# A change to a kernel

A Trainium2 kernel in raw Bass. Each change is traced through the code before it is run; then its result is given, and at the end why.

## The inputs

From the reference program:

~~~python
kernel_name = 'mk_dlrm_tower_d1_rec_r8_5bc315'
~~~

The reference program's inputs, by name, type and shape:

~~~text
r_dense_features: float32 [512, 128]
ids: int32 [512, 26]
tbl_0: float32 [12500, 128]
tbl_1: float32 [1000, 128]
tbl_2: float32 [1250, 128]
tbl_3: float32 [12500, 128]
tbl_4: float32 [125000, 128]
tbl_5: float32 [1250, 128]
tbl_6: float32 [12500, 128]
tbl_7: float32 [12500, 128]
tbl_8: float32 [1250, 128]
tbl_9: float32 [1000, 128]
tbl_10: float32 [1000, 128]
tbl_11: float32 [1000, 128]
tbl_12: float32 [1250, 128]
tbl_13: float32 [1250, 128]
tbl_14: float32 [1250, 128]
tbl_15: float32 [1000, 128]
tbl_16: float32 [1250, 128]
tbl_17: float32 [12500, 128]
tbl_18: float32 [1250, 128]
tbl_19: float32 [1250, 128]
tbl_20: float32 [1250, 128]
tbl_21: float32 [1000, 128]
tbl_22: float32 [1000, 128]
tbl_23: float32 [1250, 128]
tbl_24: float32 [1250, 128]
tbl_25: float32 [1000, 128]
W_top1: float32 [607, 512]
b_top1: float32 [512]
W_top2: float32 [512, 256]
b_top2: float32 [256]
W_top3: float32 [256, 1]
~~~

## The kernel

This version passes the check below. Parts that the changes do not touch are left out, as marked.

~~~python
import concourse.bass as bass
from concourse import mybir
from contextlib import ExitStack
F32 = mybir.dt.float32
F32R = mybir.dt.float32r
I32 = mybir.dt.int32
ACT = mybir.ActivationFunctionType
ALU = mybir.AluOpType
P = 128
B = 512
TILES = B // P
ROWS = [12500, 1000, 1250, 12500, 125000, 1250, 12500, 12500, 1250, 1000, 1000, 1000, 1250,
        1250, 1250, 1000, 1250, 12500, 1250, 1250, 1250, 1000, 1000, 1250, 1250, 1000]
NTAB = len(ROWS)
NF = NTAB + 1
SLOTS = 32
ONE_HOT = [1, 9, 10, 11, 2, 15, 5, 21, 22, 25]
GATHERED = [f for f in range(NTAB) if f not in ONE_HOT]
KP = P
CHUNKS = [-(-ROWS[f] // P) for f in ONE_HOT]
MAXC = max(CHUNKS)
CHUNK0 = [sum(CHUNKS[:i]) for i in range(len(ONE_HOT) + 1)]
NOH, NG = len(ONE_HOT), len(GATHERED)
SLOT_FEATURE = [0] + [f + 1 for f in GATHERED] + [f + 1 for f in ONE_HOT]
GROUPS_AHEAD = 5
UNIT = 32
NCK = B // UNIT
FIRST = 16
PER_GATHER = P // UNIT
GROUP = NG // PER_GATHER
assert FIRST == NG and FIRST // GROUP * UNIT == P
assert GROUP * PER_GATHER == NG and NG * UNIT == B
NG_COL = NF
QUADS = P // 32
Q = P // QUADS
CHUNK_Q = 8
NCH = Q // CHUNK_Q
CUT = 14
BAND, WRAP = 14, 13
NPAIRS = (NF - CUT) * BAND + (CUT - 1) * WRAP
ONE_AT = NPAIRS
KT, KR = 3, -(-(NPAIRS + 1) // 3)
NBAND = KT * KR
WRAP_AT = (NF - CUT) * BAND
assert NPAIRS == NF * (NF - 1) // 2 and KR <= WRAP_AT
def band_pair(n):
    if n < WRAP_AT:
        r, e = divmod(n, BAND)
        return CUT + r, CUT + r - BAND + e
    if n < NPAIRS:
        r, e = divmod(n - WRAP_AT, WRAP)
        return divmod((NF + 1) * r + BAND + 1 + e, NF)
    return None
HALVES, HB = 2, B // 2
# ... lines 55 to 57 left out
OH_RING, IDS_RING, RAW_RING = 8, 4, 3
WARM_UP = 9
def pair_rows_of_w1():
    rows, seen = [], set()
# ... lines 62 to 72 left out
BIAS_ROW = ONE_AT // KR * P + ONE_AT % KR
ACT_CHUNK = [(i, c) for i in range(NOH) for c in ((3, 6) if i % 2 else (4,) if CHUNKS[i] > 8 else (5,))]
DVE_CHUNK = [(i, c) for i in range(NOH) for c in range(CHUNKS[i]) if (i, c) not in ACT_CHUNK]
def chunks_made(chunks, i):
    return len([k for k in chunks if k[0] <= i])
PIECES = [[(0, 4), (4, CHUNKS[0])]] + [[(0, c)] for c in CHUNKS[1:]]
LO_PIECES = [PIECES[0]] + [[(0, 4), (4, 7), (7, 10)] if c > 8 else [(0, 3), (3, 6), (6, 8)] for c in CHUNKS[1:]]
assert all(p[-1][1] == c for p, c in zip(LO_PIECES, CHUNKS))
def pieces_split(pieces, i, c=None):
    return sum(len(p) for p in pieces[:i]) + len([p for p in pieces[i] if c is None or p[0] <= c])
AFTER_TABLE = {2: 0, 3: 1, 4: 2, 5: 3, 7: 4, 9: 5}
W_PIECES = {i: [] for i in range(NOH)}
W_PIECES.update({9: list(range(7))})
W_LOADS = sum(len(k) for k in W_PIECES.values()) + 2
LOOK_ORDER = [("dense",)] + [("group", c) for c in AFTER_TABLE.values()]
LOOK_ORDER += [("group", 6), ("group", 7), ("group", 8), ("turn", 0), ("group", 9), ("group", 10), ("turn", 1)]
LOOK_ORDER += [("group", 11), ("group", 12), ("layer2", 0), ("group", 13), ("turn", 2)]
LOOK_ORDER += [("group", 14), ("group", 15), ("h1", 2), ("group", 16)]
LOOK = {what: n for n, what in enumerate(LOOK_ORDER)}
assert [k[1] for k in LOOK_ORDER if k[0] == "group"] == list(range(NCK + 1))
def look_on_act(what):
    return what[0] == "group"
LOOK_ACT = [w for w in LOOK_ORDER if look_on_act(w)]
LOOK_DVE = [w for w in LOOK_ORDER if not look_on_act(w)]
LATE_ORDER = [("table", i) for i in range(NOH)]
LATE_ORDER += [("layer1", 0, 0), ("layer1", 0, 1), ("rows", 2), ("rows", 3), ("rows", 4)]
LATE = {what: n for n, what in enumerate(LATE_ORDER)}
def late_on_act(what):
    return what[0] == "table" or what in (("rows", 2), ("rows", 4))
LATE_ACT = [w for w in LATE_ORDER if late_on_act(w)]
LATE_DVE = [w for w in LATE_ORDER if not late_on_act(w)]
LO_ROW = 32
def build(nc, dense, ids_rows_first, ids_rows, ids_bcast, gathered, padded, w1, w2, b2, w3, out):
    with ExitStack() as ctx:
        def sb(name, shape, dt=F32):
            return ctx.enter_context(nc.sbuf_tensor(name, shape, dt))
        def sem(name):
            return ctx.enter_context(nc.semaphore(name))
        idx_first = sb("idx_first", [P, FIRST], I32)
        idx_parts = sb("idx_parts", [P, 2, NCK * GROUP - FIRST], I32)
        idx = sb("idx", [P, NCK * GROUP], I32)
        ids = sb("ids", [P, IDS_RING, B], I32)
        row0 = {c: sb(f"row_of_partition_{c}", [P, c]) for c in sorted(set(CHUNKS))}
        x_rows = sb("x_rows", [P, TILES, P])
        e_rows = sb("e_rows", [P, GROUPS_AHEAD, GROUP, P])
        table = sb("table", [P, RAW_RING, MAXC, P])
        table_hi = sb("table_hi", [P, 2, MAXC, P], F32R)
        table_lo = sb("table_lo", [P, 2, MAXC, P], F32R)
        onehot = sb("onehot", [P, OH_RING, B], F32R)
        distance = sb("distance", [P, 2, B])
        eT = sb("eT", [P, B, SLOTS])
        x_hi = sb("x_hi", [P, B], F32R)
        x_lo = sb("x_lo", [P, B], F32R)
        dots = sb("dots", [P, 2, NG_COL, Q])
        flip_flat = sb("flip", [P, NG_COL * Q + BAND])
# ... lines 128 to 136 left out
        w2_raw = sb("w2_raw", [P, N1, H2])
        w2_hi = sb("w2_hi", [P, N1, H2], F32R)
        w2_lo = onehot[:, 4:6, :].rearrange("p a (k n) -> p (a k) n", n=H2)
        w3_sb = sb("w3_sb", [P, H2])
        b2_sb = sb("b2_sb", [LO_ROW + 1, H2])
        b2_rows = sb("b2_rows", [P, H2], F32R)
        bias_rows = sb("bias_rows", [P, P], F32R)
        h1_hi = onehot[:, 0:2, :].rearrange("p a (k b) -> p (a k) b", b=HB)
        h1_lo = onehot[:, 2:4, :].rearrange("p a (k b) -> p (a k) b", b=HB)
        h1_rows = x_rows[:, :, :].rearrange("p t d -> p (t d)")
        y = sb("y", [P, TILES])
        ident = sb("ident", [P, P])
        one_col = sb("one_col", [P, P])
        look = ctx.enter_context(nc.psum_tensor("look", [P, 2, B], F32))
        gram = ctx.enter_context(nc.psum_tensor("gram", [P, 2, CHUNK_Q, P], F32))
        late = ctx.enter_context(nc.psum_tensor("late", [P, 2, B], F32))
        idx_first_in = sem("idx_first_in")
        idx_in = sem("idx_in")
        ids_in = [sem(f"ids_in{k}") for k in range(IDS_RING)]
        table0_in = [sem(f"table0_in{k}") for k in range(2)]
        table_in = [sem(f"table_in{k}") for k in range(RAW_RING)]
        x_in = sem("x_in")
# ... lines 159 to 162 left out
        ident_ready = sem("ident_ready")
# ... lines 164 to 171 left out
        band_ready = sem("band_ready")
        band_one = sem("band_one")
        act_warm = sem("act_warm")
        onehot_act = sem("onehot_act")
        onehot_dve = sem("onehot_dve")
        onehot_used = sem("onehot_used")
        look_full = sem("look_full")
        look_act = sem("look_act")
        look_dve = sem("look_dve")
        x_hi_ready = sem("x_hi_ready")
        w_sum = sem("w_sum")
        bias_zero = sem("bias_zero")
        w_hi = sem("w_hi")
        w_lo = sem("w_lo")
        gram_full = sem("gram_full")
        dots_act = sem("dots_act")
        dots_dve = sem("dots_dve")
        late_full = sem("late_full")
        late_act = sem("late_act")
        late_dve = sem("late_dve")
# ... lines 192 to 202 left out
        def wait_look_done(eng, what):
            if look_on_act(what):
                eng.wait_ge(look_act, LOOK_ACT.index(what) + 1)
            else:
                eng.wait_ge(look_dve, LOOK_DVE.index(what) + 1)
        def wait_look_full(eng, what):
            eng.wait_ge(look_full, LOOK[what] + 1)
        def wait_late_done(eng, what):
            if late_on_act(what):
                eng.wait_ge(late_act, LATE_ACT.index(what) + 1)
            else:
                eng.wait_ge(late_dve, LATE_DVE.index(what) + 1)
        def wait_late_full(eng, what):
            eng.wait_ge(late_full, LATE[what] + 1)
        def wait_onehot_free(eng, free):
            if free < 0:
                return
            k = max(a for a in range(NOH) if CHUNK0[a] <= free)
            if free == CHUNK0[k + 1] - 1:
                wait_late_full(eng, ("table", k))
            else:
                eng.wait_ge(onehot_used, free + 1 - k)
        @block.sync
        def _(sp):
            def load_table(i):
                c = CHUNKS[i]
                if i >= RAW_RING:
                    sp.wait_ge(lo_ready, pieces_split(LO_PIECES, i - RAW_RING))
                sp.dma_start(table[0:KP, i % RAW_RING, 0:c, :],
                             padded[i].rearrange("(p c) d -> p c d", c=c)).then_inc(table_in[i % RAW_RING], 16)
            def load_ids(i):
                if i >= IDS_RING:
                    sp.wait_ge(onehot_dve, chunks_made(DVE_CHUNK, i - IDS_RING))
                    sp.wait_ge(onehot_act, chunks_made(ACT_CHUNK, i - IDS_RING))
                sp.dma_start(ids[:, i % IDS_RING, :], ids_bcast[ONE_HOT[i]:ONE_HOT[i] + 1, :].to_broadcast([P, B])
                             ).then_inc(ids_in[i % IDS_RING], 16)
            def load_w(k):
                if k <= K1:
                    sp.dma_start(w1_raw[:, k, :], w1[:, k, :]).then_inc(w_in, 16)
                else:
                    sp.dma_start(w2_raw[:, 2 * (k - K1 - 1):2 * (k - K1), :],
                                 w2[:, 2 * (k - K1 - 1):2 * (k - K1), :]).then_inc(w_in, 16)
            sp.dma_start(table[0:KP, 0, 0:PIECES[0][0][1], :], padded[0].rearrange(
                "(p c) d -> p c d", c=CHUNKS[0])[:, 0:PIECES[0][0][1], :]).then_inc(table0_in[0], 16)
            load_ids(0)
            load_ids(1)
            load_table(1)
            load_ids(2)
            sp.dma_start(idx_parts[:, :, :], ids_rows).then_inc(idx_in, 16)
            for i in range(2, NOH):
                load_table(i)
                if i == 2:
                    sp.dma_start(x_rows[:, :, :], dense.rearrange("(t p) d -> p t d", p=P)).then_inc(x_in, 16)
                if i + 1 < NOH:
                    load_ids(i + 1)
                for k in W_PIECES[i]:
                    load_w(k)
            sp.dma_start(b2_sb[:, :], b2.to_broadcast([LO_ROW + 1, H2])).then_inc(w_in, 16)
            sp.dma_start(w3_sb[:, :], w3.to_broadcast([P, H2])).then_inc(w_in, 16)
            sp.wait_ge(y_ready, TILES - 1)
            sp.dma_start(out, y[:, :]).then_inc(y_out, 16)
            sp.wait_ge(y_out, 16)
        @block.gpsimd
        def _(pool):
            for c in sorted(row0):
                pool.iota(row0[c][:, :], pattern=[[1, c]], base=0, channel_multiplier=c,
                          allow_small_or_imprecise_dtypes=True).then_inc(row0_ready, 1)
            pool.memset(one_col[:, :], 1.0).then_inc(ident_ready, 1)
            pool.wait_ge(ident_ready, 1)
            pool.affine_select(out=ident[:, :], in_=one_col[:, :], compare_op=ALU.is_equal, fill=0.0,
                               base=0, pattern=[[-1, P]], channel_multiplier=1).then_inc(ident_ready, 1)
            pool.wait_ge(idx_first_in, 16)
            for n in range(FIRST):
# ... lines 276 to 280 left out
            for c in range(FIRST // GROUP, NCK):
                if c >= GROUPS_AHEAD:
                    wait_look_full(pool, ("group", c - GROUPS_AHEAD))
                if c * GROUP == FIRST:
                    pool.wait_ge(idx_ready, 1)
# ... lines 286 to 292 left out
        def h1_bank(n):
            if n == 2:
                return look[:, LOOK["h1", n] % 2, :]
            q = CHUNK_Q // 2 if n == 3 else 0
            return gram[:, 4 - n, q:q + N1, :].rearrange("b q n -> b (q n)")
        def straight_pairs():
            return flip_flat[:, CUT * Q:CUT * Q + (NF - CUT) * (Q + 1)].rearrange("p (g e) -> p g e", e=Q + 1)[:, :, 0:BAND]
        def wrapped_pairs():
            return flat[:, BAND + 1:].rearrange("p (g e) -> p g e", e=NF + 1)[:, :, 0:WRAP]
        def rows_for_wrap():
            return flat[:, 0:CUT * NF].rearrange("p (g f) -> p g f", f=NF), flip[:, 0:CUT, 0:NF]
        def band_part(t, start, count, width):
            return band[:, t % 2, start:start + count * width].rearrange("p (g e) -> p g e", e=width)
        def last_turned_bank(k):
            return gram[0:KR, 0 if k == 1 else 1, CHUNK_Q // 2 if k == 2 else 0, :]
        def late_layer2(t):
            if t == 1:
                return gram[:, 0, CHUNK_Q // 2:CHUNK_Q // 2 + H2 // P, :].rearrange("b q n -> b (q n)")
            return look[:, LOOK[("group", NCK) if t == 2 else ("h1", 2)] % 2, 0:H2]
        @block.tensor
        def _(pe):
            def look_bank(what):
                n = LOOK[what]
                if n >= 2:
                    wait_look_done(pe, LOOK_ORDER[n - 2])
                return look[:, n % 2, :]
            def late_bank(what):
                n = LATE[what]
                if n >= 2:
                    wait_late_done(pe, LATE_ORDER[n - 2])
                return late[:, n % 2, :]
            def turn_dense():
                pe.wait_ge(ident_ready, 2)
                pe.wait_ge(x_in, 16)
                bank = look_bank(("dense",))
                for t in range(TILES):
                    last = pe.transpose(bank[:, t * P:(t + 1) * P], x_rows[:, t, :], ident[:, :])
                last.then_inc(look_full, 1)
            def one_hot_product(i):
                bank = late_bank(("table", i))
                for c in range(CHUNKS[i]):
                    if c in [a for a, _ in PIECES[i]]:
                        pe.wait_ge(hi_ready, pieces_split(PIECES, i, c))
                    if c in [a for a, _ in LO_PIECES[i]]:
                        pe.wait_ge(lo_ready, pieces_split(LO_PIECES, i, c))
                    if (i, c) in ACT_CHUNK:
                        pe.wait_ge(onehot_act, ACT_CHUNK.index((i, c)) + 1)
                    else:
                        pe.wait_ge(onehot_dve, DVE_CHUNK.index((i, c)) + 1)
                    hot = onehot[0:KP, (CHUNK0[i] + c) % OH_RING, :]
                    pe.matmul(bank, table_hi[0:KP, i % 2, c, :], hot, start=c == 0, stop=False)
                    last = pe.matmul(bank, table_lo[0:KP, i % 2, c, :], hot, start=False, stop=c == CHUNKS[i] - 1)
                    if c < CHUNKS[i] - 1:
                        last.then_inc(onehot_used, 1)
                last.then_inc(late_full, 1)
            def turn_group(c):
                bank = look_bank(("group", c))
                for k in range(GROUP):
                    n = c * GROUP + k
                    pe.wait_ge(gather_in[n % len(gather_in)], 16 * (n // len(gather_in) + 1))
                    last = pe.transpose(bank[:, k * P:(k + 1) * P], e_rows[:, c % GROUPS_AHEAD, k, :], ident[:, :])
                last.then_inc(look_full, 1)
            def turn_last(half):
                bank = look_bank(("group", NCK - 1 + half))
                for k in range(2):
                    n = (NCK - 1) * GROUP + 2 * half + k
                    pe.wait_ge(gather_in[n % len(gather_in)], 16 * (n // len(gather_in) + 1))
                    last = pe.transpose(bank[:, k * P:(k + 1) * P],
                                        e_rows[:, (NCK - 1) % GROUPS_AHEAD, 2 * half + k, :], ident[:, :])
                last.then_inc(look_full, 1)
            def gram_chunk(n, quads=range(CHUNK_Q)):
                if n == 0:
                    wait_late_done(pe, ("table", NOH - 1))
                    wait_look_done(pe, ("dense",))
                    pe.wait_ge(pads_ready, 1)
                wait_look_done(pe, ("group", max(n, FIRST // GROUP - 1) if quads[0] == 0 else n + 1))
                if n >= 2:
                    pe.wait_ge(dots_act, n - 1)
                    pe.wait_ge(dots_dve, n - 1)
                for q in quads:
                    for j in range(QUADS):
                        b = n * UNIT + q * QUADS + j
                        last = pe.matmul(gram[j * SLOTS:(j + 1) * SLOTS, n % 2, q, 0:NG_COL], eT[:, b, :],
                                         eT[:, b, 0:NG_COL], start=True, stop=True)
                last.then_inc(gram_full, 1)
            def turn_pairs(t):
                bank = look_bank(("turn", t))
                pe.wait_ge(band_ready, 2 * (t + 1))
                for k in range(KT):
                    last = pe.transpose(bank[0:KR, k * P:(k + 1) * P], band[:, t % 2, k * KR:(k + 1) * KR], ident[:, :])
                last.then_inc(look_full, 1)
            def turn_last_pairs(k):
                pe.wait_ge(dots_act, NCK)
                pe.wait_ge(dots_dve, NCK)
                pe.wait_ge(band_ready, 2 * (TILES - 1) + 1)
                if k:
                    pe.wait_ge(band_act, 1)
                pe.transpose(last_turned_bank(k), band[:, (TILES - 1) % 2, k * KR:(k + 1) * KR],
                             ident[:, :]).then_inc(pairs_turned, 1)
            def layer1_out(bank, n):
                return bank[:, (n % 2) * HB:(n % 2 + 1) * HB]
            def layer1_dense(h):
                if h == 0:
                    pe.wait_ge(w_hi, K1)
                    pe.wait_ge(w_lo, K1)
                cols = slice(h * HB, (h + 1) * HB)
                for i in range(2):
                    bank = late_bank(("layer1", h, i))
                    for n in (2 * i, 2 * i + 1):
                        o, rows = layer1_out(bank, n), slice(n * P, (n + 1) * P)
                        pe.matmul(o, w1_hi[:, KT, rows], x_hi[:, cols], start=n % 2 == 0, stop=False,
                                  skip_group_check=True)
                        pe.matmul(o, w1_lo[:, KT, rows], x_hi[:, cols], start=False, stop=False,
                                  skip_group_check=True)
                        pe.matmul(o, w1_hi[:, KT, rows], x_lo[:, cols], start=False, stop=False,
                                  skip_group_check=True)
            def layer1_pairs(h):
                def products(i, weights, pairs, last_of_bank):
                    bank = late[:, LATE["layer1", h, i] % 2, :]
                    for n in (2 * i, 2 * i + 1):
                        rows = slice(n * P, (n + 1) * P)
                        for k in range(KT):
                            for w in weights:
                                last = pe.matmul(layer1_out(bank, n), w[0:KR, k, rows], pairs[0:KR, k, :], start=False,
                                                 stop=last_of_bank and k == KT - 1, skip_group_check=True)
                    return last
# ... lines 419 to 425 left out
            def layer2_bank(t):
                if t == 0:
                    return look[:, LOOK["layer2", t] % 2, 0:H2]
                return late_layer2(t)
            def layer2_bias(t):
                if t == 0:
                    look_bank(("layer2", t))
                elif t == 1:
                    pe.wait_ge(dots_act, NCK - 1)
                    pe.wait_ge(dots_dve, NCK - 1)
                else:
                    wait_look_done(pe, ("group", NCK) if t == 2 else ("h1", 2))
                pe.matmul(layer2_bank(t), bias_rows[:, :], b2_rows[:, :], start=True, stop=False)
            def layer2_step(t, k, stop):
                rows = slice(t % 2 * P, (t % 2 + 1) * P)
                pe.matmul(layer2_bank(t), h1_hi[:, k, rows], w2_hi[:, k, :], start=False, stop=False)
                pe.matmul(layer2_bank(t), h1_lo[:, k, rows], w2_hi[:, k, :], start=False, stop=False)
                return pe.matmul(layer2_bank(t), h1_hi[:, k, rows], w2_lo[:, k, :], start=False, stop=stop)
            def layer2_first_half(t):
                if t == 0:
                    pe.wait_ge(w_hi, K1 + N1 + 1)
                    pe.wait_ge(w_lo, K1 + N1 + 1)
                    wait_late_done(pe, ("layer1", 0, 1))
                layer2_bias(t)
                for k in range(N1):
                    last = layer2_step(t, k, k == N1 - 1)
                last.then_inc(look_full if t == 0 else last_full, 1)
            def rows_products(t, bank, weights, units, start=False, stop=False):
                cols, pair_cols = slice(t * P, (t + 1) * P), slice(t % 2 * P, (t % 2 + 1) * P)
                for side, w, k in weights:
                    if k == KT:
                        left = (x_hi, x_lo)[side][:, cols]
                        right = w[:, KT, units]
                    else:
                        left = (pT_hi, pT_lo)[side][0:KR, k, pair_cols]
                        right = w[0:KR, k, units]
                    last = pe.matmul(bank, left, right, start=start, stop=stop)
                    start = False
                return last
            DENSE = [(0, w1_hi, KT), (0, w1_lo, KT), (1, w1_hi, KT)]
            def layer1_rows_2():
                bank = late_bank(("rows", 2))
                units = slice(0, H1)
                rows_products(2, bank, DENSE, units, start=True)
                pe.wait_ge(pT_hi_ready, 3)
                for k in range(KT):
                    rows_products(2, bank, [(0, w1_hi, k), (0, w1_lo, k)], units)
                wait_look_done(pe, ("turn", 2))
                rows_products(2, bank, [(1, w1_hi, k) for k in range(KT - 1)], units)
                rows_products(2, bank, [(1, w1_hi, KT - 1)], units, stop=True).then_inc(late_full, 1)
            def rows_3(n):
                return late[:, LATE["rows", n] % 2, 0:H1 // 2], slice(H1 // 2, H1) if n == 3 else slice(0, H1 // 2)
            def layer1_rows_3_dense():
                for n in (3, 4):
                    late_bank(("rows", n))
                    bank, units = rows_3(n)
                    rows_products(3, bank, DENSE, units, start=True)
            def layer1_rows_3(k, n):
                bank, units = rows_3(n)
                if k < KT:
                    pe.wait_ge(pT_hi_ready, 3 + k + 1)
                    rows_products(3, bank, [(0, w1_hi, k), (0, w1_lo, k)], units)
                else:
                    pe.wait_ge(pT_lo_ready, KT)
                    rows_products(3, bank, [(1, w1_hi, j) for j in range(KT - 1)], units)
                    rows_products(3, bank, [(1, w1_hi, KT - 1)], units, stop=True).then_inc(late_full, 1)
            def turn_h1(n, ks):
                if n == 2:
                    look_bank(("h1", n))
                bank = h1_bank(n)
                wait_late_done(pe, ("rows", n))
                for k in ks:
                    last = pe.transpose(bank[:, k * P:(k + 1) * P], h1_rows[:, k * P:(k + 1) * P], ident[:, :])
                last.then_inc(look_full if n == 2 else h1_last_full, 1)
            def layer2_rows_2_high(ks):
                rows = slice(0, P)
                if ks[0] == 0:
                    layer2_bias(2)
                    pe.wait_ge(h1_hi_ready, 3)
                for k in ks:
                    pe.matmul(layer2_bank(2), h1_hi[:, k, rows], w2_hi[:, k, :], start=False, stop=False)
                    pe.matmul(layer2_bank(2), h1_hi[:, k, rows], w2_lo[:, k, :], start=False, stop=False)
            def layer2_rows_2_low(ks):
                wait_look_done(pe, ("h1", 2))
                for k in ks:
                    last = pe.matmul(layer2_bank(2), h1_lo[:, k, 0:P], w2_hi[:, k, :], start=False, stop=k == N1 - 1)
                if ks[-1] == N1 - 1:
                    last.then_inc(third_full, 1)
            def layer2_rows_3():
                t = TILES - 1
                rows = slice(t % 2 * P, (t % 2 + 1) * P)
                for n, ks in ((3, (2, 3)), (4, (0, 1))):
# ... lines 518 to 522 left out
                    for k in ks:
                        last = pe.matmul(layer2_bank(t), h1_lo[:, k, rows], w2_hi[:, k, :], start=False,
                                         stop=n == 4 and k == ks[-1])
                last.then_inc(last_full, 1)
            pe.wait_ge(ident_ready, 2)
            for _ in range(WARM_UP):
                pe.matmul(gram[:, 0, 0, :], ident[:, :], ident[:, :], start=True, stop=True)
            for i in range(NOH):
                one_hot_product(i)
                if i in AFTER_TABLE:
                    turn_group(AFTER_TABLE[i])
                if i == 1:
                    turn_dense()
            turn_group(6)
            gram_chunk(0)
            gram_chunk(1)
            gram_chunk(2)
            turn_group(7)
            gram_chunk(3)
            gram_chunk(4)
            turn_group(8)
            gram_chunk(5)
            turn_pairs(0)
            gram_chunk(6)
# ... lines 547 to 561 left out
            turn_pairs(2)
            gram_chunk(13)
            turn_group(14)
            layer1_rows_2()
            turn_last(0)
            gram_chunk(14)
            turn_h1(2, range(N1))
            turn_last(1)
            gram_chunk(15, range(CHUNK_Q // 2))
            gram_chunk(15, range(CHUNK_Q // 2, CHUNK_Q))
            layer1_rows_3_dense()
            layer2_first_half(1)
            layer2_rows_2_high((0, 1))
            turn_last_pairs(0)
            layer2_rows_2_high((2,))
            turn_last_pairs(1)
            turn_last_pairs(2)
            layer2_rows_2_high((3,))
            layer1_rows_3(0, 3)
# ... lines 581 to 592 left out
            layer2_rows_3()
        def dots_copy(copy, n, half):
            t, c = divmod(n, NCH)
            a, b = half * CHUNK_Q // 2, (half + 1) * CHUNK_Q // 2
            return copy(dots[:, t % 2, :, c * CHUNK_Q + a:c * CHUNK_Q + b],
                        gram[:, n % 2, a:b, 0:NG_COL].rearrange("f q g -> f g q"))
        def turned(t):
            cols = slice(t % 2 * P, (t % 2 + 1) * P)
            src = look[0:KR, LOOK["turn", t] % 2, 0:KT * P].rearrange("p (k j q) -> p k j q", k=KT, j=QUADS)
            return [src] + [x[0:KR, :, cols].rearrange("p k (q j) -> p k j q", j=QUADS) for x in (pT_hi, pT_lo)]
        def last_turned(k):
            return last_turned_bank(k).rearrange("p (j q) -> p j q", j=QUADS)
        def w_piece(k):
            if k < K1:
                return w1_raw[:, k, :], w1_hi[:, k, :], w1_lo[:, k, :]
            return w2_raw[:, k - K1, :], w2_hi[:, k - K1, :], w2_lo[:, k - K1, :]
        @block.scalar
        def _(act):
            def copy(dst, src):
                return act.activation(dst, src, ACT.Copy)
            def split_hi(i):
                if i >= 2:
                    wait_late_full(act, ("table", i - 2))
                for k, (a, c) in enumerate(PIECES[i]):
                    if i == 0:
                        act.wait_ge(table0_in[k], 16)
                    else:
                        act.wait_ge(table_in[i % RAW_RING], 16 * len([j for j in range(1, i + 1) if j % RAW_RING == i % RAW_RING]))
                    copy(table_hi[0:KP, i % 2, a:c, :], table[0:KP, i % RAW_RING, a:c, :]).then_inc(hi_ready, 1)
            def one_hot(i, c):
                n = ACT_CHUNK.index((i, c))
                free = CHUNK0[i] + c - OH_RING
                act.activation(distance[0:KP, n % 2, :], ids[0:KP, i % IDS_RING, :], ACT.Abs,
                               bias=row0[CHUNKS[i]][0:KP, c:c + 1], scale=-1.0).then_inc(distance_ready, 1)
                wait_onehot_free(act, free)
                act.wait_ge(distance_ready, n + 1)
                act.activation(onehot[0:KP, (free + OH_RING) % OH_RING, :], distance[0:KP, n % 2, :], ACT.Relu,
                               bias=1.0, scale=-1.0).then_inc(onehot_act, 1)
            def table_copy(i):
                wait_late_full(act, ("table", i))
                copy(eT[:, :, 1 + NG + i], late[:, LATE["table", i] % 2, :]).then_inc(late_act, 1)
            act.dma_start(idx_first[:, :], ids_rows_first).then_inc(idx_first_in, 16)
            act.dma_start(table[0:KP, 0, PIECES[0][1][0]:, :][:, 0:PIECES[0][1][1] - PIECES[0][1][0], :],
                          padded[0].rearrange("(p c) d -> p c d", c=CHUNKS[0])[:, PIECES[0][1][0]:, :]
                          ).then_inc(table0_in[1], 16)
            act.wait_ge(band_one, 1)
            copy(distance[0:1, 0, 0:1], band[0:1, 0, ONE_AT:ONE_AT + 1]).then_inc(act_warm, 1)
            act.wait_ge(row0_ready, len(row0))
            split_hi(0)
            def group(c):
                wait_look_full(act, ("group", c))
                if c < FIRST // GROUP:
                    copy(eT[:, 0:P, 1 + c * GROUP:1 + (c + 1) * GROUP],
                         look[:, LOOK["group", c] % 2, :].rearrange("d (f b) -> d b f", f=GROUP)).then_inc(look_act, 1)
                    return
                copy(eT[:, c * UNIT:(c + 1) * UNIT, 1:1 + NG],
                     look[:, LOOK["group", c] % 2, :].rearrange("d (f b) -> d b f", f=NG)).then_inc(look_act, 1)
            def early_group(i):
                if i in AFTER_TABLE:
                    group(AFTER_TABLE[i])
            def one_hots(i):
                act.wait_ge(ids_in[i % IDS_RING], 16 * (i // IDS_RING + 1))
                for a, c in ACT_CHUNK:
                    if a == i:
                        one_hot(i, c)
            act.wait_ge(act_warm, 1)
            one_hots(0)
            for i in range(NOH):
                if i + 1 < NOH:
                    split_hi(i + 1)
                if i == 2:
                    wait_look_full(act, ("dense",))
                    bank = look[:, LOOK["dense",] % 2, :]
                    copy(eT[:, :, 0], bank)
                    copy(x_hi[:, :], bank).then_inc(x_hi_ready, 1)
                if i >= 1:
                    table_copy(i - 1)
                early_group(i - 1)
                if i + 1 < NOH:
                    one_hots(i + 1)
            table_copy(NOH - 1)
            early_group(NOH - 1)
            group(6)
            act.wait_ge(w_in, 16 * W_LOADS)
            act.wait_ge(w_sum, 1)
            def dots_chunk(n):
                t, c = divmod(n, NCH)
                if t >= 2 and c == 0:
                    act.wait_ge(flip_ready, t - 1)
                act.wait_ge(gram_full, n + 1)
                dots_copy(copy, n, 0).then_inc(dots_act, 1)
            def wrapped_band():
                act.wait_ge(flat_act, 1)
                copy(band_part(TILES - 1, WRAP_AT, CUT - 1, WRAP), wrapped_pairs()).then_inc(band_act, 1)
            def flat_half():
                act.wait_ge(band_ready, 2 * (TILES - 1))
                act.wait_ge(flip_ready, TILES)
                flat_rows, flip_rows = rows_for_wrap()
                copy(flat_rows, flip_rows).then_inc(flat_act, 1)
            def w_split(k):
                raw, hi, _ = w_piece(k)
                copy(hi, raw).then_inc(w_hi, 1)
            def last_group(half):
                c = NCK - 1 + half
                wait_look_full(act, ("group", c))
                b = (NCK - 1) * UNIT + half * (UNIT // 2)
                copy(eT[:, b:b + UNIT // 2, 1:1 + NG],
                     look[:, LOOK["group", c] % 2, 0:2 * P].rearrange("d (f b) -> d b f", f=NG)).then_inc(look_act, 1)
            def turn_hi(t):
                if t == 2:
                    wait_late_full(act, ("layer1", 0, 1))
                wait_look_full(act, ("turn", t))
                src, hi, _ = turned(t)
                copy(hi, src).then_inc(pT_hi_ready, 1)
            def last_cols(pT, k):
                return pT[0:KR, k, (TILES - 1) % 2 * P:].rearrange("p (q j) -> p j q", j=QUADS)
            def turn_last_hi():
                for k in range(KT):
                    act.wait_ge(pairs_turned, k + 1)
                    copy(last_cols(pT_hi, k), last_turned(k)).then_inc(pT_hi_ready, 1)
            def h1_split():
                for i in range(2):
                    wait_late_full(act, ("layer1", 0, i))
                    act.activation(h1_hi[:, 2 * i:2 * i + 2, :], late[:, LATE["layer1", 0, i] % 2, :].rearrange(
                        "n (k b) -> n k b", k=2), ACT.Relu).then_inc(h1_hi_ready, 1)
            def relu_rows(n, units):
                if n > 2:
                    wait_look_full(act, ("h1", 2))
                wait_late_full(act, ("rows", n))
                act.activation(h1_rows[:, units], late[:, LATE["rows", n] % 2, 0:units.stop - units.start],
                               ACT.Relu).then_inc(late_act, 1)
            def h1_rows_split(n, ks):
# ... lines 725 to 731 left out
                else:
                    act.wait_ge(h1_last_full, n - 2)
                copy(h1_hi[:, ks, t % 2 * P:(t % 2 + 1) * P],
                     h1_bank(n).rearrange("n (k b) -> n k b", k=N1)[:, ks, :]).then_inc(h1_hi_ready, 1)
            dots_chunk(0)
            w_split(0)
            dots_chunk(1)
            w_split(1)
            dots_chunk(2)
            group(7)
            w_split(2)
            dots_chunk(3)
            w_split(3)
            dots_chunk(4)
            group(8)
            dots_chunk(5)
            turn_hi(0)
            dots_chunk(6)
            group(9)
            dots_chunk(7)
            w_split(4)
# ... lines 753 to 760 left out
            act.wait_ge(bias_zero, 4)
            copy(b2_rows[0:LO_ROW + 1, :], b2_sb[:, :]).then_inc(w_hi, 1)
            h1_split()
            dots_chunk(10)
# ... lines 765 to 784 left out
        def _(dve):
            copy = dve.tensor_copy
            def split_lo(i, piece):
                a, c = LO_PIECES[i][piece]
                dve.wait_ge(hi_ready, pieces_split(PIECES, i, a))
                dve.tensor_tensor(table_lo[0:KP, i % 2, a:c, :], table[0:KP, i % RAW_RING, a:c, :],
                                  table_hi[0:KP, i % 2, a:c, :].bitcast(F32), ALU.subtract).then_inc(lo_ready, 1)
            def one_hot(i, c):
                n = CHUNK0[i] + c
                wait_onehot_free(dve, n - OH_RING)
                dve.tensor_scalar(onehot[0:KP, n % OH_RING, :], ids[0:KP, i % IDS_RING, :],
                                  row0[CHUNKS[i]][0:KP, c:c + 1], None, ALU.is_equal).then_inc(onehot_dve, 1)
            dve.memset(band[:, :, ONE_AT:], 1.0).then_inc(band_one, 1)
            dve.memset(eT[:, :, NF:SLOTS], 0.0).then_inc(pads_ready, 1)
            dve.wait_ge(row0_ready, len(row0))
            def one_hots(i, mine):
                for c in mine:
                    one_hot(i, c)
# ... lines 803 to 808 left out
            for i in range(NOH):
# ... lines 810 to 813 left out
                    one_hots(i + 1, mine[:third])
                    split_lo(i + 1, 0)
                    one_hots(i + 1, mine[third:-third])
                    split_lo(i + 1, 1)
                    one_hots(i + 1, mine[-third:])
                    split_lo(i + 1, 2)
                if i == 0:
                    dve.wait_ge(idx_in, 16)
                    dve.tensor_tensor(idx[:, FIRST:], idx_parts[:, 0, :], idx_parts[:, 1, :], ALU.add).then_inc(idx_ready, 1)
                if i == 2:
                    dve.wait_ge(x_hi_ready, 1)
                    dve.tensor_tensor(x_lo[:, :], look[:, LOOK["dense",] % 2, :], x_hi[:, :].bitcast(F32),
                                      ALU.subtract).then_inc(look_dve, 1)
            dve.memset(b2_rows[:, :].bitcast(F32), 0.0).then_inc(bias_zero, 1)
            dve.memset(bias_rows[:, :].bitcast(F32), 0.0).then_inc(bias_zero, 1)
            dve.wait_ge(bias_zero, 2)
            dve.memset(bias_rows[0:1, :].bitcast(F32), 1.0).then_inc(bias_zero, 1)
            dve.memset(bias_rows[LO_ROW:LO_ROW + 1, :].bitcast(F32), 1.0).then_inc(bias_zero, 1)
            dve.wait_ge(w_in, 16 * W_LOADS)
            dve.tensor_tensor(w1_raw[:, KT, :], w1_raw[:, KT, :], w1_raw[:, KT + 1, :], ALU.add
                              ).then_inc(w_sum, 1)
            def dots_chunk(n):
                dve.wait_ge(gram_full, n + 1 if n < NCK - 1 else NCK + 1)
                dots_copy(copy, n, 1).then_inc(dots_dve, 1)
            def w_split(k):
                raw, hi, lo = w_piece(k)
                dve.wait_ge(w_hi, k + 1)
                dve.tensor_tensor(lo, raw, hi.bitcast(F32), ALU.subtract).then_inc(w_lo, 1)
            def flip_tile(t):
                if t >= 2:
                    wait_look_full(dve, ("turn", t - 2))
                dve.wait_ge(dots_act, (t + 1) * NCH)
                dve.wait_ge(dots_dve, (t + 1) * NCH)
                dve.transpose(flip[:, :, :], dots[:, t % 2, :, :]).then_inc(flip_ready, 1)
                dve.wait_ge(flip_ready, t + 1)
                flat_rows, flip_rows = rows_for_wrap()
                copy(flat_rows, flip_rows).then_inc(flat_ready, 1)
                copy(band_part(t, 0, NF - CUT, BAND), straight_pairs()).then_inc(band_ready, 1)
                dve.wait_ge(flat_ready, t + 1)
                copy(band_part(t, WRAP_AT, CUT - 1, WRAP), wrapped_pairs()).then_inc(band_ready, 1)
            def flip_last_tile():
                t = TILES - 1
                wait_look_full(dve, ("turn", t - 2))
                dve.wait_ge(dots_act, NCK)
                dve.wait_ge(dots_dve, NCK)
                dve.transpose(flip[:, 0:CUT, :], dots[:, t % 2, 0:CUT, :]).then_inc(flip_ready, 1)
                dve.transpose(flip[:, CUT:, :], dots[:, t % 2, CUT:, :]).then_inc(flip_ready, 1)
                dve.wait_ge(flip_ready, TILES + 1)
                copy(band_part(t, 0, NF - CUT, BAND), straight_pairs()).then_inc(band_ready, 1)
            def turn_lo(t):
                dve.wait_ge(pT_hi_ready, t + 1)
                src, hi, lo = turned(t)
                dve.tensor_tensor(lo, src, hi.bitcast(F32), ALU.subtract).then_inc(look_dve, 1)
            def last_cols(pT, k):
                return pT[0:KR, k, (TILES - 1) % 2 * P:].rearrange("p (q j) -> p j q", j=QUADS)
            def turn_last_lo():
                for k in range(KT):
                    dve.wait_ge(pT_hi_ready, 3 + k + 1)
                    dve.tensor_tensor(last_cols(pT_lo, k), last_turned(k), last_cols(pT_hi, k).bitcast(F32),
                                      ALU.subtract).then_inc(pT_lo_ready, 1)
            def relu_rows_3():
                wait_look_full(dve, ("h1", 2))
                wait_late_full(dve, ("rows", 3))
                dve.tensor_scalar(h1_rows[:, H1 // 2:], late[:, LATE["rows", 3] % 2, 0:H1 // 2], 0.0, None, ALU.max
                                  ).then_inc(late_dve, 1)
            def h1_rows_rest(n, ks):
                t = min(n, TILES - 1)
                cols = slice(t % 2 * P, (t % 2 + 1) * P)
                dve.wait_ge(h1_hi_ready, n + 1)
                dve.tensor_tensor(h1_lo[:, ks, cols],
                                  h1_bank(n).rearrange("n (k b) -> n k b", k=N1)[:, ks, :],
                                  h1_hi[:, ks, cols].bitcast(F32), ALU.subtract
                                  ).then_inc(look_dve if n == 2 else h1_last_lo, 1)
            def h1_rest(h):
                for i in range(2):
                    dve.wait_ge(h1_hi_ready, 2 * h + i + 1)
                    rows = slice(2 * i, 2 * i + 2)
                    dve.scalar_tensor_tensor(out=h1_lo[:, rows, :],
                                             in0=late[:, LATE["layer1", h, i] % 2, :].rearrange(
                                                 "n (k b) -> n k b", k=2),
                                             scalar=0.0, in1=h1_hi[:, rows, :].bitcast(F32),
                                             op0=ALU.max, op1=ALU.subtract).then_inc(late_dve, 1)
            def layer3(t):
                if t == 0:
# ... lines 898 to 905 left out
                done = dve.scalar_tensor_tensor(out=bank, in0=bank, scalar=0.0, in1=w3_sb[:, :],
                                                op0=ALU.max, op1=ALU.mult, accum_out=y[:, t:t + 1])
                done.then_inc(y_ready if t else look_dve, 1)
            dots_chunk(0)
            w_split(0)
            dots_chunk(1)
            w_split(1)
            dots_chunk(2)
            w_split(2)
            dots_chunk(3)
            flip_tile(0)
            dots_chunk(4)
            w_split(3)
            dots_chunk(5)
            turn_lo(0)
            dots_chunk(6)
            dots_chunk(7)
            flip_tile(1)
            w_split(4)
# ... lines 925 to 953 left out
def kernel(**inputs):
# ... lines 955 to 957 left out
    ids = np.ascontiguousarray(inputs["ids"])
# ... lines 959 to 964 left out
            w1_rows[n] = w1[r]
    w1_rows[KT * P:K1 * P] = w1[0:P]
    w1_rows[K1 * P:] = w1[P + npairs:]
    last = (NCK - 1) * UNIT
    bases = np.cumsum([0] + [ROWS[f] for f in GATHERED])[:NG]
    order = ids[:, GATHERED].reshape(NCK, UNIT, GROUP, PER_GATHER).transpose(3, 1, 0, 2).reshape(P, NCK * GROUP)
    starts = np.broadcast_to(bases.reshape(1, GROUP, PER_GATHER, 1), (NCK, GROUP, PER_GATHER, UNIT))
    starts = starts.transpose(2, 3, 0, 1).reshape(P, NCK * GROUP).astype(ids.dtype)
    order, starts = np.array(order), np.array(starts)
    order[:, -GROUP:] = ids[last:, GATHERED].reshape(2, UNIT // 2, 2, NG // 2).transpose(3, 1, 0, 2).reshape(P, GROUP)
    starts[:, -GROUP:] = np.broadcast_to(bases.reshape(2, NG // 2).T[:, None, None, :],
                                         (NG // 2, UNIT // 2, 2, 2)).reshape(P, GROUP)
    arrays = {
        "dense": np.ascontiguousarray(inputs["r_dense_features"]),
        "ids_rows_first": np.ascontiguousarray(ids[:P, GATHERED]),
        "ids_rows": np.ascontiguousarray(np.stack([order[:, FIRST:], starts[:, FIRST:]], axis=1)),
        "ids_bcast": np.ascontiguousarray(ids.T),
        "w1": np.ascontiguousarray(w1_rows.reshape(K1 + 1, P, H1).transpose(1, 0, 2)),
        "w2": np.ascontiguousarray(np.asarray(inputs["W_top2"]).reshape(N1, P, H2).transpose(1, 0, 2)),
        "b2": np.ascontiguousarray(np.asarray(inputs["b_top2"]).reshape(1, H2)),
        "w3": np.ascontiguousarray(np.asarray(inputs["W_top3"]).reshape(1, H2)),
    }
    arrays["gathered"] = np.concatenate([np.asarray(inputs[f"tbl_{f}"]) for f in GATHERED], axis=0)
    for f, c in zip(ONE_HOT, CHUNKS):
        rows = np.asarray(inputs[f"tbl_{f}"])
# ... lines 990 to 992 left out
    ap = {name: nc.dram_tensor(f"in_{name}", a.shape, mybir.dt.from_np(a.dtype), kind="ExternalInput").ap()
          for name, a in arrays.items()}
    out = nc.dram_tensor("out_y", (P, TILES), F32, kind="ExternalOutput").ap()
# ... lines 996 to 1000 left out
~~~

## The check

Each version is built for the chip and then run in the instruction-level simulator with its race detector on. The run must end, and the outputs must be finite and agree with the reference within bounds. A version can fail by a data race, a semaphore race, a deadlock, NaN or inf, wrong values, a read of memory that it has not written, or a refusal by the build. The simulator fills memory that was never written with NaN and refuses most reads of bytes that still belong to an earlier tile.

## Change 1, to the kernel above

~~~diff
--- before.py
+++ after.py
@@ -84,7 +84,7 @@
 W_PIECES = {i: [] for i in range(NOH)}
 W_PIECES.update({9: list(range(7))})
 W_LOADS = sum(len(k) for k in W_PIECES.values()) + 2
-LOOK_ORDER = [("dense",)] + [("group", c) for c in AFTER_TABLE.values()]
+LOOK_ORDER = [("group", c) for c in AFTER_TABLE.values()]
 LOOK_ORDER += [("group", 6), ("group", 7), ("group", 8), ("turn", 0), ("group", 9), ("group", 10), ("turn", 1)]
 LOOK_ORDER += [("group", 11), ("group", 12), ("layer2", 0), ("group", 13), ("turn", 2)]
 LOOK_ORDER += [("group", 14), ("group", 15), ("h1", 2), ("group", 16)]
@@ -113,7 +113,7 @@
         idx = sb("idx", [P, NCK * GROUP], I32)
         ids = sb("ids", [P, IDS_RING, B], I32)
         row0 = {c: sb(f"row_of_partition_{c}", [P, c]) for c in sorted(set(CHUNKS))}
-        x_rows = sb("x_rows", [P, TILES, P])
+        x_T = sb("x_T", [P, B])
         e_rows = sb("e_rows", [P, GROUPS_AHEAD, GROUP, P])
         table = sb("table", [P, RAW_RING, MAXC, P])
         table_hi = sb("table_hi", [P, 2, MAXC, P], F32R)
@@ -143,7 +143,7 @@
         bias_rows = sb("bias_rows", [P, P], F32R)
         h1_hi = onehot[:, 0:2, :].rearrange("p a (k b) -> p (a k) b", b=HB)
         h1_lo = onehot[:, 2:4, :].rearrange("p a (k b) -> p (a k) b", b=HB)
-        h1_rows = x_rows[:, :, :].rearrange("p t d -> p (t d)")
+        h1_rows = x_T
         y = sb("y", [P, TILES])
         ident = sb("ident", [P, P])
         one_col = sb("one_col", [P, P])
@@ -178,7 +178,9 @@
         look_full = sem("look_full")
         look_act = sem("look_act")
         look_dve = sem("look_dve")
+        x_ready = sem("x_ready")
         x_hi_ready = sem("x_hi_ready")
+        x_lo_ready = sem("x_lo_ready")
         w_sum = sem("w_sum")
         bias_zero = sem("bias_zero")
         w_hi = sem("w_hi")
@@ -252,7 +254,7 @@
             for i in range(2, NOH):
                 load_table(i)
                 if i == 2:
-                    sp.dma_start(x_rows[:, :, :], dense.rearrange("(t p) d -> p t d", p=P)).then_inc(x_in, 16)
+                    sp.dma_start(x_T[:, :], dense).then_inc(x_in, 16)
                 if i + 1 < NOH:
                     load_ids(i + 1)
                 for k in W_PIECES[i]:
@@ -321,13 +323,6 @@
                 if n >= 2:
                     wait_late_done(pe, LATE_ORDER[n - 2])
                 return late[:, n % 2, :]
-            def turn_dense():
-                pe.wait_ge(ident_ready, 2)
-                pe.wait_ge(x_in, 16)
-                bank = look_bank(("dense",))
-                for t in range(TILES):
-                    last = pe.transpose(bank[:, t * P:(t + 1) * P], x_rows[:, t, :], ident[:, :])
-                last.then_inc(look_full, 1)
             def one_hot_product(i):
                 bank = late_bank(("table", i))
                 for c in range(CHUNKS[i]):
@@ -357,15 +352,21 @@
                 for k in range(2):
                     n = (NCK - 1) * GROUP + 2 * half + k
                     pe.wait_ge(gather_in[n % len(gather_in)], 16 * (n // len(gather_in) + 1))
+                    if half and k:
+                        bank = late_bank(("rows", 3))
                     last = pe.transpose(bank[:, k * P:(k + 1) * P],
                                         e_rows[:, (NCK - 1) % GROUPS_AHEAD, 2 * half + k, :], ident[:, :])
-                last.then_inc(look_full, 1)
+                    if half or k:
+                        last.then_inc(look_full, 1)
             def gram_chunk(n, quads=range(CHUNK_Q)):
                 if n == 0:
                     wait_late_done(pe, ("table", NOH - 1))
-                    wait_look_done(pe, ("dense",))
+                    pe.wait_ge(x_ready, 1)
                     pe.wait_ge(pads_ready, 1)
-                wait_look_done(pe, ("group", max(n, FIRST // GROUP - 1) if quads[0] == 0 else n + 1))
+                if quads[0] <= CHUNK_Q // 2:
+                    wait_look_done(pe, ("group", max(n, FIRST // GROUP - 1) if quads[0] == 0 else n + 1))
+                else:
+                    pe.wait_ge(look_act, LOOK_ACT.index(("group", n + 1)) + 2)
                 if n >= 2:
                     pe.wait_ge(dots_act, n - 1)
                     pe.wait_ge(dots_dve, n - 1)
@@ -393,6 +394,8 @@
                 return bank[:, (n % 2) * HB:(n % 2 + 1) * HB]
             def layer1_dense(h):
                 if h == 0:
+                    pe.wait_ge(x_hi_ready, 1)
+                    pe.wait_ge(x_lo_ready, 1)
                     pe.wait_ge(w_hi, K1)
                     pe.wait_ge(w_lo, K1)
                 cols = slice(h * HB, (h + 1) * HB)
@@ -531,8 +534,6 @@
                 one_hot_product(i)
                 if i in AFTER_TABLE:
                     turn_group(AFTER_TABLE[i])
-                if i == 1:
-                    turn_dense()
             turn_group(6)
             gram_chunk(0)
             gram_chunk(1)
@@ -568,7 +569,8 @@
             turn_h1(2, range(N1))
             turn_last(1)
             gram_chunk(15, range(CHUNK_Q // 2))
-            gram_chunk(15, range(CHUNK_Q // 2, CHUNK_Q))
+            gram_chunk(15, range(4, 6))
+            gram_chunk(15, range(6, 8))
             layer1_rows_3_dense()
             layer2_first_half(1)
             layer2_rows_2_high((0, 1))
@@ -661,10 +663,8 @@
                 if i + 1 < NOH:
                     split_hi(i + 1)
                 if i == 2:
-                    wait_look_full(act, ("dense",))
-                    bank = look[:, LOOK["dense",] % 2, :]
-                    copy(eT[:, :, 0], bank)
-                    copy(x_hi[:, :], bank).then_inc(x_hi_ready, 1)
+                    act.wait_ge(x_in, 16)
+                    copy(eT[:, :, 0], x_T[:, :]).then_inc(x_ready, 1)
                 if i >= 1:
                     table_copy(i - 1)
                 early_group(i - 1)
@@ -694,10 +694,16 @@
                 copy(hi, raw).then_inc(w_hi, 1)
             def last_group(half):
                 c = NCK - 1 + half
+                b = (NCK - 1) * UNIT + half * (UNIT // 2)
+                bank = look[:, LOOK["group", c] % 2, 0:2 * P].rearrange("d (k f b) -> d k b f", k=2, f=NG)
                 wait_look_full(act, ("group", c))
-                b = (NCK - 1) * UNIT + half * (UNIT // 2)
-                copy(eT[:, b:b + UNIT // 2, 1:1 + NG],
-                     look[:, LOOK["group", c] % 2, 0:2 * P].rearrange("d (f b) -> d b f", f=NG)).then_inc(look_act, 1)
+                if half == 0:
+                    copy(eT[:, b:b + UNIT // 2, 1:1 + NG].rearrange("d (k b) f -> d k b f", k=2), bank).then_inc(look_act, 1)
+                else:
+                    copy(eT[:, b:b + UNIT // 4, 1:1 + NG], bank[:, 0]).then_inc(look_act, 1)
+                    act.wait_ge(look_full, LOOK["group", c] + 2)
+                    copy(eT[:, b + UNIT // 4:b + UNIT // 2, 1:1 + NG], late[:, LATE["rows", 3] % 2, P:2 * P].rearrange(
+                        "d (f b) -> d b f", f=NG)).then_inc(look_act, 1)
             def turn_hi(t):
                 if t == 2:
                     wait_late_full(act, ("layer1", 0, 1))
@@ -740,6 +746,7 @@
             dots_chunk(2)
             group(7)
             w_split(2)
+            copy(x_hi[:, :], x_T[:, :]).then_inc(x_hi_ready, 1)
             dots_chunk(3)
             w_split(3)
             dots_chunk(4)
@@ -820,10 +827,6 @@
                 if i == 0:
                     dve.wait_ge(idx_in, 16)
                     dve.tensor_tensor(idx[:, FIRST:], idx_parts[:, 0, :], idx_parts[:, 1, :], ALU.add).then_inc(idx_ready, 1)
-                if i == 2:
-                    dve.wait_ge(x_hi_ready, 1)
-                    dve.tensor_tensor(x_lo[:, :], look[:, LOOK["dense",] % 2, :], x_hi[:, :].bitcast(F32),
-                                      ALU.subtract).then_inc(look_dve, 1)
             dve.memset(b2_rows[:, :].bitcast(F32), 0.0).then_inc(bias_zero, 1)
             dve.memset(bias_rows[:, :].bitcast(F32), 0.0).then_inc(bias_zero, 1)
             dve.wait_ge(bias_zero, 2)
@@ -833,7 +836,7 @@
             dve.tensor_tensor(w1_raw[:, KT, :], w1_raw[:, KT, :], w1_raw[:, KT + 1, :], ALU.add
                               ).then_inc(w_sum, 1)
             def dots_chunk(n):
-                dve.wait_ge(gram_full, n + 1 if n < NCK - 1 else NCK + 1)
+                dve.wait_ge(gram_full, n + 1 if n < NCK - 1 else NCK + 2)
                 dots_copy(copy, n, 1).then_inc(dots_dve, 1)
             def w_split(k):
                 raw, hi, lo = w_piece(k)
@@ -912,6 +915,8 @@
             w_split(1)
             dots_chunk(2)
             w_split(2)
+            dve.wait_ge(x_hi_ready, 1)
+            dve.tensor_tensor(x_lo[:, :], x_T[:, :], x_hi[:, :].bitcast(F32), ALU.subtract).then_inc(x_lo_ready, 1)
             dots_chunk(3)
             flip_tile(0)
             dots_chunk(4)
@@ -971,11 +976,10 @@
     starts = np.broadcast_to(bases.reshape(1, GROUP, PER_GATHER, 1), (NCK, GROUP, PER_GATHER, UNIT))
     starts = starts.transpose(2, 3, 0, 1).reshape(P, NCK * GROUP).astype(ids.dtype)
     order, starts = np.array(order), np.array(starts)
-    order[:, -GROUP:] = ids[last:, GATHERED].reshape(2, UNIT // 2, 2, NG // 2).transpose(3, 1, 0, 2).reshape(P, GROUP)
-    starts[:, -GROUP:] = np.broadcast_to(bases.reshape(2, NG // 2).T[:, None, None, :],
-                                         (NG // 2, UNIT // 2, 2, 2)).reshape(P, GROUP)
+    order[:, -GROUP:] = ids[last:, GATHERED].reshape(GROUP, UNIT // GROUP, NG).transpose(2, 1, 0).reshape(P, GROUP)
+    starts[:, -GROUP:] = np.broadcast_to(bases[:, None, None], (NG, UNIT // GROUP, GROUP)).reshape(P, GROUP)
     arrays = {
-        "dense": np.ascontiguousarray(inputs["r_dense_features"]),
+        "dense": np.ascontiguousarray(np.asarray(inputs["r_dense_features"]).T),
         "ids_rows_first": np.ascontiguousarray(ids[:P, GATHERED]),
         "ids_rows": np.ascontiguousarray(np.stack([order[:, FIRST:], starts[:, FIRST:]], axis=1)),
         "ids_bcast": np.ascontiguousarray(ids.T),
~~~

### Trace

1. The hunks, in order.
- `LOOK_ORDER` loses `("dense",)`, so every later index falls by one and every `look` bank parity flips.
- `x_rows` becomes `x_T` `[P, B]`, and `h1_rows` is now `x_T` itself.
- Semaphores `x_ready` and `x_lo_ready` are added.
- The dense DMA writes `x_T` from a transposed `dense`, and `turn_dense` goes.
- `turn_last(1)` puts its second transpose in the `late` bank of `("rows", 3)` and increments `look_full` twice.
- `gram_chunk` gets `x_ready` and a second look wait; chunk 15 is issued in three parts.
- `layer1_dense` waits on `x_hi_ready` and `x_lo_ready`.
- ACT copies `eT[:, :, 0]` from `x_T`, and later `x_hi`; DVE makes `x_lo` later.
- `last_group` reads a new layout, for half 1 from two banks. DVE's last `dots_chunk` waits `NCK + 2`.
- The host code reorders the ids of the last group and transposes dense.

2. Renumbering. Groups 0 to 8 take 0 to 8, turn 0 is 9, groups 9 and 10 are 10 and 11, turn 1 is 12, groups 11 and 12 are 13 and 14, layer2 is 15, group 13 is 16, turn 2 is 17, groups 14 and 15 are 18 and 19, h1 is 20, group 16 is 21. Does any waiter still count dense? All printed uses go through `LOOK[...]` or `.index`. `LOOK_DVE` is now turn 0, turn 1, layer2, turn 2, h1. The dense `look_dve` increment is gone together with its entry, so h1 is done at 5 and five DVE increments remain. PE issues group 0 first, after table 2, then the rest in list order; `look_full` counts agree. The removed `ident_ready` wait is also covered by `pe.wait_ge(ident_ready, 2)` before the warm-up.

3. Dense load. The host array is now `[128, 512]`, and `sp.dma_start(x_T[:, :], dense)` has equal shapes on both sides. ACT runs `act.wait_ge(x_in, 16)` before `copy(eT[:, :, 0], x_T[:, :]).then_inc(x_ready, 1)`. One DMA feeds `x_in`, so 16 means that all has landed, by the Trainium skill's DMA page. Space is unchanged: 4·128·4 = 2048 bytes per partition before, 512·4 = 2048 now. `gram_chunk(0)` waits `x_ready`, so column 0 of `eT` is written before PE reads it.

4. `x_hi` and `x_lo`. ACT writes `x_hi` after `w_split(2)` and increments `x_hi_ready`; DVE waits for that, reads `x_T` and `x_hi`, and increments `x_lo_ready`. Could DVE's earlier stop close a cycle? DVE stands after `dots_chunk(2)` and `w_split(2)`. ACT must get past `group(7)`, which needs PE's gram chunks 0 to 2 and turn 7. Chunk 2 asks `dots_dve >= 1`, already given; turn 7 (index 7) asks group 5 done, earlier on ACT. Pool's gather for group 7 asks group 2 to be full. Nothing there asks for DVE's `dots_chunk(3)`, and ACT's `w_split(2)` precedes the new copy without needing DVE. No cycle.

5. Is `x_lo` read before it exists? The first reader is `layer1_dense(0)`, with both new waits inside `if h == 0`. `rows_products` comes later on the same PE stream, since layer1 entries 10 and 11 precede rows 2 at 12 in `LATE_ORDER`. The two SBUF inputs of the DVE subtract both start at partition 0, so the quadrant warning of the Trainium skill's VectorE page does not apply.

6. `x_T` is overwritten as `h1_rows`. `relu_rows(2)` waits `late_full` for rows 2; PE raises that after `layer1_dense(0)`, which waited for `x_lo_ready` and `x_hi_ready`. DVE's and ACT's reads of `x_T` are thus complete, the `eT` read too through `x_ready`. `relu_rows_3` waits later still. Ordered on every path.

7. `turn_last`. Half 0: index 19, bank 1, both transposes in `look`, and `if half or k` gives one increment, to 20. After `turn_h1(2)` the count is 21. Half 1: index 21, bank 1, waits group 15 (`look_act` 16). k=0 writes `look[:, 1, 0:128]` and raises 22. k=1 takes `late_bank(("rows", 3))`: index 13, bank 1, waits `LATE_ORDER[11]`, layer1 (0,1), done by DVE. It writes columns 128 to 255 and raises 23. Is ACT's read in `h1_split` of that `late` bank also over? DVE's `h1_rest` waits `h1_hi_ready` before it increments `late_dve`, so yes. That same wait was already met before PE's `layer2_first_half(0)`, so it cannot block.

8. ACT's half 1 waits 22, reads `look` bank 1, then waits `LOOK["group", c] + 2` = 23 and reads `late[:, 1, 128:256]`. PE meanwhile writes only the `late` bank while ACT reads `look`, and both transposes are complete at their increments. No bank collision there.

9. Does `layer1_rows_3_dense` overwrite `late` bank 1 during that read? It writes `late[:, 1, 0:256]` with `start=True`, and its `late_bank` wait covers only layer1 (0,1). Just before, PE issues `gram_chunk(15, range(6, 8))`, which waits `LOOK_ACT.index(("group", 16)) + 2` = 18. There are 17 groups and one extra increment, so 18 arrives only with the second copy. PE's queue blocks there, and the overwrite comes after the read.

10. Chunk 15. Quads 0–3 cover batches 480–495 and wait group 15. Quads 4–5 cover 496–503 and take the `quads[0] <= CHUNK_Q // 2` branch to group 16, count 17. Quads 6–7 cover 504–511, count 18. `gram_full` ends at 15 + 3 = 18 = `NCK + 2`, which DVE awaits; ACT waits 16 and reads quads 0–3. Four quads are 4·128·4 = 2048 bytes, one bank, so ACT's half and PE's remaining writes lie in different banks.

11. The layout. `reshape(4, 8, 16).transpose(2, 1, 0)` gives partition f·8+b and column g with batch 480+8g+b; `starts` broadcasts `bases` over the same `(16, 8, 4)`. A transposed block has column f·8+b. Half 0 reads `(k f b)` with k=2, f=16, b=8 into `eT` split as `(k b)`: batches 480–487 and 488–495. Half 1 writes 496–503 from `bank[:, 0]` and 504–511 from `late` with `(f b)`. All match, with shapes `[P, 2, 8, 16]` or `[P, 8, 16]`. `turned` already carries four-dimensional patterns of the same rank. `bank[:, 0]` leaves trailing dims implicit, in NumPy style.

12. Later users of the flipped banks. `late_layer2(2)` is `look` bank 1 and waits group 16 at 17; the second copy reads no `look` bytes, so 17 suffices. `late_layer2(3)` uses the h1 bank 0 and waits h1 done. Both follow the index.

13. The left-out parts of `h1_rows_split`, `layer1_pairs`, `layer2_rows_3`, `layer3` and `kernel` are not printed; nothing is claimed about them.

14. No fault found in the printed lines. The riskiest new access is the last transpose lodged in the `late` bank of rows 3, closed by `pe.wait_ge(look_act, LOOK_ACT.index(("group", n + 1)) + 2)` before the bank is reused. The forecast is that the version passes.

Verdict before the run: it passes the check (chance of passing: 88 in 100).

### Result

The version passed the check. It also gave the right result on a Trainium2 chip.

## Why change 1 passed

A near version failed with a data race:

~~~text
PsumBankConflict: PSUM bank conflict (core 0): Activation READ(look) and the earlier PE WRITE(look) both use PSUM bank 1, partitions 0-31, and nothing orders them: the earlier instruction is PE instruction #807 and engine Activation is only synchronized with PE instructions through #806.
Prior Instruction I-1404 :  PE Matmult wait:S[gather_in3]>=64 out=[dt.float32@look_set+640:[[1024, 128], [1, 128]]] in=[dt.float32@ident_set:[[128, 128], [1, 128]], dt.float32@e_rows_set+384:[[2560, 128], [1, 128]]] start_tensor_calc=True stop_tensor_calc=True is_transpose=True tile_size=(128, 128) tile_position=(0, 0)  update:S[look_full]++1
[cut]
~~~

From that version to this one:

~~~diff
--- before.py
+++ after.py
@@ -353,4 +353,6 @@
                     n = (NCK - 1) * GROUP + 2 * half + k
                     pe.wait_ge(gather_in[n % len(gather_in)], 16 * (n // len(gather_in) + 1))
+                    if half and k:
+                        bank = late_bank(("rows", 3))
                     last = pe.transpose(bank[:, k * P:(k + 1) * P],
                                         e_rows[:, (NCK - 1) % GROUPS_AHEAD, 2 * half + k, :], ident[:, :])
@@ -701,5 +703,6 @@
                     copy(eT[:, b:b + UNIT // 4, 1:1 + NG], bank[:, 0]).then_inc(look_act, 1)
                     act.wait_ge(look_full, LOOK["group", c] + 2)
-                    copy(eT[:, b + UNIT // 4:b + UNIT // 2, 1:1 + NG], bank[:, 1]).then_inc(look_act, 1)
+                    copy(eT[:, b + UNIT // 4:b + UNIT // 2, 1:1 + NG], late[:, LATE["rows", 3] % 2, P:2 * P].rearrange(
+                        "d (f b) -> d b f", f=NG)).then_inc(look_act, 1)
             def turn_hi(t):
                 if t == 2:
~~~

The place most likely to break is the split of the last group, where the first copy on ACT may now start before PE has done the second transpose. In `turn_last(1)`, `if half or k: last.then_inc(look_full, 1)` raises `look_full` to 22 after the first transpose, and ACT then reads `look` bank 1 while PE may still be issuing the second.

In the near version that second transpose also went to `look` bank 1. The message shows it: PE #807 writes `look_set+640`, which is 512 + 128, column 128 of bank 1. ACT is synchronized only through #806, evidently the first transpose. The columns differ, but the bank is the same. The message states the conflict by bank and partitions, and the Trainium skill's PSUM page says the same: two engines on one bank and quadrant collide even at disjoint columns.

The passing version takes `bank = late_bank(("rows", 3))` for k=1, and ACT reads `late[:, LATE["rows", 3] % 2, P:2 * P]` only after `act.wait_ge(look_full, LOOK["group", c] + 2)`, which is 23. The borrowed bank is then held by `pe.wait_ge(look_act, LOOK_ACT.index(("group", n + 1)) + 2)`, which is 18: PE cannot begin the rows 3 products in it until ACT's second copy is complete.

The trace in hindsight. Step 8 decided it, with steps 7 and 9: the two engines work in different banks between counts 22 and 23, and the `late` bank is free before and held after. One word of step 8 is too strong: PE does not write "only" the `late` bank during ACT's reads, since after count 23 it may go on to `gram_chunk(15, range(CHUNK_Q // 2))` in the `gram` banks; those are not `look` bank 1 either, so its conclusion stands. Recounted: indices 19, 20 and 21, `look_full` 22 and 23, `look_act` 17 and 18, `gram_full` 15 + 3 = 18, batches 480 to 511, and 2048 bytes per four quads.

Step 7's remark about `layer2_first_half(0)` rests on a call in left-out lines, though `LOOK_ORDER` supports its place. The simulator pass settles for the simulator the doubts about patterns, ordering and the unprinted functions; the chip run gave the right result too.

To carry over. When a change signals a consumer after the first of several writes into a PSUM bank, check that the remaining writes go to another bank (or at least another quadrant) or wait until the consumer's read is complete, since disjoint columns do not separate two engines. For a borrowed bank, check the waits both before its first write and before its next reuse.
